# A change to a kernel

A Trainium2 kernel in raw Bass. Each change is traced through the code before it is run; then its result is given, and at the end why.

## The inputs

From the reference program:

~~~python
kernel_name = 'mk_adj_resnorm_d1_adj_r2_44ead8'
_drawn_inputs = setup_inputs
def setup_inputs(seed: int=0):
    np.random.seed(seed)
    _w = jnp.asarray
    def _rec_inputs():
        import jax
        import jax.numpy as jnp
        _gk = jax.random.key(seed)
        x = -1.394e-06 + 0.9999 * jax.random.normal(jax.random.fold_in(_gk, 1), (4096, 256), jnp.float32)
        _a = jax.random.bernoulli(jax.random.fold_in(_gk, 2), 0.000976562, (4096, 4096))
        _a = jnp.logical_or(_a, jnp.swapaxes(_a, -1, -2))
        _a = jnp.logical_or(_a, jnp.eye(4096, dtype=bool))
        adj = _a
        return (x, adj)
    x, adj = _rec_inputs()
    def _L0_gnn_setup():
        import jax, jax.numpy as jnp
        import numpy as np
        import math
        N = 4096
        D_IN = 256
        LOCAL_D = 256
        GLOBAL_D = 256
        key = jax.random.key(seed)
        ks = jax.random.split(key, 16)
        s = 1.0 / math.sqrt(D_IN)
        adj = jax.random.bernoulli(ks[0], 0.01, (N, N))
        adj = adj | jnp.eye(N, dtype=bool)
        return {'adj_matrix': adj, 'x': jax.random.normal(ks[1], (N, D_IN), jnp.float32), 'masked_x': jax.random.normal(ks[2], (N, D_IN), jnp.float32), 'Wlq': jax.random.normal(ks[3], (D_IN, LOCAL_D), jnp.float32) * s, 'Wlk': jax.random.normal(ks[4], (D_IN, LOCAL_D), jnp.float32) * s, 'Wlv': jax.random.normal(ks[5], (D_IN, D_IN), jnp.float32) * s, 'blv': jax.random.normal(ks[6], (D_IN,), jnp.float32) * 0.01, 'Wgq': jax.random.normal(ks[7], (D_IN, GLOBAL_D), jnp.float32) * s, 'Wgk': jax.random.normal(ks[8], (D_IN, GLOBAL_D), jnp.float32) * s, 'Wgv': jax.random.normal(ks[9], (D_IN, D_IN), jnp.float32) * s, 'bgv': jax.random.normal(ks[10], (D_IN,), jnp.float32) * 0.01, 'Wes': jax.random.normal(ks[11], (D_IN, 1), jnp.float32) * s, 'Wev': jax.random.normal(ks[12], (D_IN, D_IN), jnp.float32) * s, 'bev': jax.random.normal(ks[13], (D_IN,), jnp.float32) * 0.01}
    _L0_gnn_all = _L0_gnn_setup()
    _L0_gnn_in = {k: v for k, v in _L0_gnn_all.items() if k in ('masked_x', 'Wlq', 'Wlk', 'Wlv', 'blv', 'Wgq', 'Wgk', 'Wgv', 'bgv', 'Wes', 'Wev', 'bev')}
    del _L0_gnn_all
    return {'x': x, 'adj': adj, 'L0_gnn_masked_x': _L0_gnn_in['masked_x'], 'L0_gnn_Wlq': _L0_gnn_in['Wlq'], 'L0_gnn_Wlk': _L0_gnn_in['Wlk'], 'L0_gnn_Wlv': _L0_gnn_in['Wlv'], 'L0_gnn_blv': _L0_gnn_in['blv'], 'L0_gnn_Wgq': _L0_gnn_in['Wgq'], 'L0_gnn_Wgk': _L0_gnn_in['Wgk'], 'L0_gnn_Wgv': _L0_gnn_in['Wgv'], 'L0_gnn_bgv': _L0_gnn_in['bgv'], 'L0_gnn_Wes': _L0_gnn_in['Wes'], 'L0_gnn_Wev': _L0_gnn_in['Wev'], 'L0_gnn_bev': _L0_gnn_in['bev']}
def setup_inputs(seed=0):
    import zlib
    import numpy as np
    out = dict(_drawn_inputs(seed))
    spreads = {}
    factors = {'L0_gnn_blv': 8.0,
     'L0_gnn_Wgq': 8.0,
     'L0_gnn_Wgk': 8.0,
     'L0_gnn_Wgv': 50.544,
     'L0_gnn_bgv': 64.0,
     'L0_gnn_bev': 64.0}
    for name, (base, spread) in spreads.items():
        noise = np.random.default_rng([zlib.crc32(name.encode()), seed]).standard_normal(out[name].shape)
        drawn = base * np.exp(spread * noise) if base else spread * noise
        out[name] = jnp.asarray(drawn.astype(out[name].dtype))
    for name, factor in factors.items():
        out[name] = (out[name] * factor).astype(out[name].dtype)
    return out
~~~

## The kernel

This version passes the check below.

~~~python
import concourse.bass as bass
from concourse import mybir
from concourse.alu_op_type import AluOpType as ALU
from contextlib import ExitStack
FP32 = mybir.dt.float32
F32R = mybir.dt.float32r
U8 = mybir.dt.uint8
ACT = mybir.ActivationFunctionType
AX = mybir.AxisListType.X
P = 128
N = 4096
D = 256
DC = D // P
KT = N // P
QB = 256
NB = N // QB
QT = QB // P
GK = 4
GW = GK * QB
GB = KT // GK
RING = 11
NG = NB * GB
VW = D + 2
EW = D + 2
ES = 2
EO = D + 4
OW = D + 1
LAG_EXP = 9
LAG_PV = 10
STEPS = NG + LAG_PV
LW = 512
NL = N // LW
SCALE = 1.0 / 16.0
MASKED = -1e9
EPS = 1e-5
def held_apart(eng, count, passed):
    if not isinstance(count, int):
        eng.sem_inc(passed, 1)
def build(nc, x, xT, mxT, mx, mask, w, out):
    ctx = ExitStack()
    with ctx:
        def sb(name, shape, dt, to=ctx):
            return to.enter_context(nc.sbuf_tensor(name, shape, dt))
        def pb(name, shape, to=ctx):
            return to.enter_context(nc.psum_tensor(name, shape, FP32))
        def sem(name):
            return ctx.enter_context(nc.semaphore(name))
        q_dram = nc.dram_tensor("queries", (NB, P, DC, QB), FP32, kind="Internal").ap()
        e_dram = nc.dram_tensor("self_values", (NB, P, QT, EO), FP32, kind="Internal").ap()
        k_hi = sb("k_hi", [P, DC, N], F32R)
        k_lo = sb("k_lo", [P, DC, N], F32R)
        v_hi = sb("v_hi", [P, KT, VW], F32R)
        v_lo = sb("v_lo", [P, KT, D], F32R)
        g_val = sb("g_val", [P, OW], FP32)
        blv = sb("blv", [P, D], FP32)
        ident = sb("ident", [P, P], FP32)
        one = sb("one", [P, 4], FP32)
        consts = sb("consts", [P, 4], FP32)
        q_raw = sb("q_raw", [P, DC, QB], FP32)
        q_in = sb("q_in", [P, 2, 2, DC, QB], F32R)
        mask_in = sb("mask_in", [P, 2, GW], U8)
        q_loaded, q_hi_done, q_split = sem("q_loaded"), sem("q_hi_done"), sem("q_split")
        mask_loaded = [sem("mask_even"), sem("mask_odd")]
        last_stores = prologue(
            nc, sb, pb, sem, xT, mxT, w, mask, q_dram, e_dram, k_hi, k_lo, v_hi, v_lo, g_val, blv, ident, one, consts,
            q_raw, q_in, mask_in, q_loaded, q_hi_done, q_split, mask_loaded)
        attention(
            nc, sb, pb, sem, x, mx, mask, out, q_dram, e_dram, k_hi, k_lo, v_hi, v_lo, g_val, blv, ident, one, consts,
            q_raw, q_in, mask_in, q_loaded, q_hi_done, q_split, mask_loaded, last_stores)
def prologue(nc, sb, pb, sem, xT, mxT, w, mask, q_dram, e_dram, k_hi, k_lo, v_hi, v_lo, g_val, blv, ident, one, consts,
             q_raw, q_in, mask_in, q_loaded, q_hi_done, q_split, mask_loaded):
    WARM = 5
    XS = 4
    AHEAD = 2
    own = ExitStack()
    with own:
        stage = sb("stage", [P, XS, DC, LW], FP32, own)
        with ExitStack() as early:
            wlq, wlk, wgq, wgk, wgv, wlv = (sb(name, [P, DC, D], FP32, early)
                                            for name in ("wlqT", "wlkT", "wgqT", "wgk", "wgv", "wlv"))
        m_lo = [sb(name, [P, DC, LW], F32R, own) for name in ("m_lo_even", "m_lo_odd")]
        m_hi = [sb(name, [P, DC, LW], F32R, own) for name in ("m_hi_odd", "m_hi_even")][::-1]
        wlv_hi = sb("wlv_hi", [P, DC, D], F32R, own)
        wlv_lo = sb("wlv_lo", [P, DC, D], F32R, own)
        wev = sb("wev", [P, DC, EW], FP32, own)
        wev_hi = sb("wev_hi", [P, DC, EW], F32R, own)
        wev_lo = sb("wev_lo", [P, DC, EW], F32R, own)
        mm_hi = sb("mm_hi", [P, DC, D], F32R, own)
        mm_lo = sb("mm_lo", [P, DC, D], F32R, own)
        bev = sb("bev", [P, EW], FP32, own)
        bgv = sb("bgv", [P, D], FP32, own)
        x_sum = sb("x_sum", [P, DC, NL], FP32, own)
        x_bar = sb("x_bar", [P, DC], FP32, own)
        x_wide = sb("x_wide", [P, DC, P], FP32, own)
        g_key = sb("g_key", [P, DC], FP32, own)
        zeros = sb("zeros", [P, D], FP32, own)
        q_out = sb("q_out", [P, DC, LW], FP32, own)
        e_out = sb("e_out", [P, LW // P, EO], FP32, own)
        m_ps = pb("m_ps", [P, DC, D], own)
        v_ps = pb("v_ps", [P, 2, LW // P, D], own)
        q_ps = v_ps[:, 0].rearrange("p (c k) d -> p c (k d)", c=DC)
        e_ps = pb("e_ps", [P, 2, 512], own)
        g_ps = pb("g_ps", [P, 512], own)
        wlv_in, blv_in = sem("wlv_in"), sem("blv_in")
        lqk_in, global_in, self_in = sem("lqk_in"), sem("global_in"), sem("self_in")
        LB = LW // QB
        x_staged = [sem(f"x_staged_{n}") for n in range(XS)]
        first_staged = [sem("first_staged_half_0"), sem("first_staged_half_1")]
        first_summed, bias_moved = sem("first_summed"), sem("bias_moved")
        m_staged = [sem("m_staged_even"), sem("m_staged_odd")]
        tidy = sem("tidy")
        wlv_split, wev_split = sem("wlv_split"), sem("wev_split")
        mm_made, mm_hi_done, mm_split = sem("mm_made"), sem("mm_hi_done"), sem("mm_split")
        key_hi, first_low, key_lo = sem("key_hi"), sem("first_low"), sem("key_lo")
        zeros_made = sem("zeros_made")
        v_made, v_hi_done, v_lo_done = sem("v_made"), sem("v_hi_done"), sem("v_lo_done")
        mean_made, g_key_made, g_key_in = sem("mean_made"), sem("g_key_made"), sem("g_key_in")
        g_score_in, g_val_made, g_val_done = sem("g_score_in"), sem("g_val_made"), sem("g_val_done")
        m_hi_done, m_lo_done = sem("m_hi_done"), sem("m_lo_done")
        q_made, q_taken = sem("q_made"), sem("q_taken")
        e_made, e_done = sem("e_made"), sem("e_done")
        q_stored = [sem(f"q_stored_half_{n}") for n in range(DC)]
        e_stored = [sem(f"e_stored_half_{n}") for n in range(LB)]
        sp_aside = sem("sp_aside")
        LT = LW // P
        HL = NL // 2
        def pieces(eng, body):
            body(0, 0)
            body(1, 1)
            with eng.Fori(1, HL) as u:
                body(2 * u, 0)
                body(2 * u + 1, 1)
        def inner(i):
            return not isinstance(i, int) or i >= 0
        block = own.enter_context(nc.Block())
        @block.sync
        def _(sp):
            rows = "(c p) n -> p c n"
            xs = xT.rearrange("(c p) (l n) -> p l c n", p=P, n=LW)
            ms = mxT.rearrange("(c p) (l n) -> p l c n", p=P, n=LW)
            def wide(name):
                return w[name].rearrange("(a n) -> a n", a=1).broadcast_to([P, D])
            def square(name):
                return w[name].rearrange(rows, p=P)
            for n in range(2):
                half = slice(QB * n, QB * (n + 1))
                sp.dma_start(stage[:, 0, :, half], xs[:, 0, :, half]).then_inc(first_staged[n], 16)
            weights = {3: [(wlq[:], square("WlqT"), lqk_in), (wlk[:], square("WlkT"), lqk_in)],
                       4: [(wgk[:], square("Wgk"), global_in), (wgq[:], square("WgqT"), global_in)],
                       5: [(wgv[:], square("Wgv"), global_in), (wev[:, :, ES:EW], square("Wev"), self_in)],
                       6: [(wev[:, 0, 0:1], w["Wes"][0:P, :], self_in), (wev[:, 1, 0:1], w["Wes"][P:D, :], self_in)],
                       7: [(bgv[:], wide("bgv"), global_in), (bev[:, ES:EW], wide("bev"), self_in), (blv[:], wide("blv"), blv_in)]}
            for i in range(1, NL):
                if i == XS:
                    sp.wait_ge(first_low, 2)
                    sp.wait_ge(first_summed, 1)
                if i > XS:
                    sp.wait_ge(key_lo, i - XS)
                sp.dma_start(stage[:, i % XS], xs[:, i]).then_inc(x_staged[i % XS], 16)
                for to, array, done in weights.get(i, []):
                    sp.dma_start(to, array).then_inc(done, 16)
            def load_m(i, h):
                if inner(i - 2):
                    sp.wait_ge(m_lo_done, i - 1)
                    held_apart(sp, i, sp_aside)
                else:
                    sp.wait_ge(key_lo, NL - XS + h)
                sp.dma_start(stage[:, h], ms[:, bass.ds(i, 1)].squeeze(1)).then_inc(m_staged[h], 16)
            def store(i):
                for n in range(2):
                    sp.wait_ge(q_taken, DC * i + n + 1)
                    held_apart(sp, i, sp_aside)
                    sp.dma_start(q_dram[bass.ds(LB * i, LB), :, n].rearrange("b p n -> p b n"),
                                 q_out[:, n].rearrange("p (b n) -> p b n", n=QB)).then_inc(q_stored[n], 16)
                    sp.wait_ge(e_done, LT * i + QT * (n + 1))
                    held_apart(sp, i, sp_aside)
                    sp.dma_start(e_dram[bass.ds(LB * i + n, 1)].squeeze(0), e_out[:, QT * n:QT * (n + 1)]).then_inc(e_stored[n], 16)
            load_m(0, 0)
            load_m(1, 1)
            with sp.Fori(1, HL) as u:
                for h in range(2):
                    load_m(2 * u + h, h)
                    store(2 * u - 2 + h)
            for n in range(2):
                sp.wait_ge(q_stored[n], 16 * (NL - 2))
            sp.dma_start(q_raw[:], q_dram[0]).then_inc(q_loaded, 16)
            sp.dma_start(mask_in[:, 0], mask[0, 0][:, 0:GW]).then_inc(mask_loaded[0], 16)
            sp.dma_start(mask_in[:, 1], mask[0, 0][:, GW:2 * GW]).then_inc(mask_loaded[1], 16)
            for i in range(NL - 2, NL):
                store(i)
        @block.scalar
        def _(act):
            rows = "(c p) n -> p c n"
            act.dma_start(wlv[:], w["Wlv"].rearrange(rows, p=P)).then_inc(wlv_in, 16)
            def keys_high(i):
                act.wait_ge(x_staged[i % XS], 16 * (i // XS + (i % XS > 0)))
                for c in range(DC):
                    nc.scalar.activation(k_hi[:, c, LW * i:LW * (i + 1)], stage[:, i % XS, c], ACT.Copy,
                                         accum_out=x_sum[:, c, i:i + 1]).then_inc(key_hi, 1)
            def values_high(i):
                act.wait_ge(v_made, i + 1)
                nc.scalar.activation(v_hi[:, LT * i:LT * (i + 1), 0:D], v_ps[:, i % 2], ACT.Copy).then_inc(v_hi_done, 1)
            for n in range(2):
                half = slice(QB * n, QB * (n + 1))
                act.wait_ge(first_staged[n], 16)
                nc.scalar.activation(k_hi[:, :, half], stage[:, 0, :, half], ACT.Copy).then_inc(key_hi, 1)
                if n == 0:
                    act.wait_ge(wlv_in, 16)
                    nc.scalar.activation(wlv_hi[:], wlv[:], ACT.Copy).then_inc(wlv_split, 1)
            for i in range(1, NL):
                keys_high(i)
                if i >= AHEAD:
                    values_high(i - AHEAD)
            act.wait_ge(mm_made, 1)
            nc.scalar.activation(mm_hi[:], m_ps[:], ACT.Copy, scale=SCALE).then_inc(mm_hi_done, 1)
            for i in range(NL - AHEAD, NL - 1):
                values_high(i)
            def rows_high(i, h):
                act.wait_ge(m_staged[h], 8 * (i - h) + 16)
                if inner(i - 2):
                    act.wait_ge(e_made, LT * (i - 1))
                nc.scalar.activation(m_hi[h][:], stage[:, h], ACT.Copy).then_inc(m_hi_done, 1)
            def take_queries(i, c, before=True):
                act.wait_ge(q_made, DC * i + c + 1)
                if before:
                    act.wait_ge(q_stored[c], 16 * i)
                nc.scalar.activation(q_out[:, c], q_ps[:, c], ACT.Copy).then_inc(q_taken, 1)
            rows_high(0, 0)
            act.wait_ge(g_score_in, 1)
            act.wait_ge(self_in, 64)
            nc.scalar.activation(wev_hi[:], wev[:], ACT.Copy).then_inc(wev_split, 1)
            values_high(NL - 1)
            act.wait_ge(g_val_made, 1)
            rows_high(1, 1)
            for i in range(2):
                for c in range(DC):
                    take_queries(i, c, i > 0)
                rows_high(i + 2, i)
            with act.Fori(1, HL - 1) as u:
                for h in range(2):
                    for c in range(DC):
                        take_queries(2 * u + h, c)
                    rows_high(2 * u + 2 + h, h)
            for c in range(DC):
                take_queries(NL - 2, c)
            act.wait_ge(q_loaded, 16)
            nc.scalar.activation(q_in[:, 0, 0], q_raw[:], ACT.Copy).then_inc(q_hi_done, 1)
            for c in range(DC):
                take_queries(NL - 1, c)
        @block.gpsimd
        def _(pool):
            nc.gpsimd.memset(one[:], 1.0).then_inc(tidy, 1)
            nc.gpsimd.memset(consts[:], -0.5).then_inc(tidy, 1)
            nc.gpsimd.memset(bev[:, 0:ES], 0.0).then_inc(tidy, 1)
            nc.gpsimd.memset(e_out[:, :, EW:EO], 1.0).then_inc(tidy, 1)
            nc.gpsimd.memset(g_val[:, D:OW], 1.0).then_inc(tidy, 1)
            nc.gpsimd.memset(ident[:], 1.0).then_inc(tidy, 1)
            pool.wait_ge(tidy, 6)
            nc.gpsimd.affine_select(ident[:], ident[:], [[-1, P]], ALU.is_equal, 0.0, base=0,
                                    channel_multiplier=1).then_inc(tidy, 1)
        @block.vector
        def _(dve):
            nc.vector.memset(zeros[:], 0.0).then_inc(zeros_made, 1)
            dve.wait_ge(tidy, 7)
            nc.vector.tensor_copy(v_hi[:, :, D:VW], one[:, 0:2].unsqueeze(1).broadcast_to([P, KT, 2])).then_inc(tidy, 1)
            for n in range(2):
                half = slice(QB * n, QB * (n + 1))
                dve.wait_ge(key_hi, n + 1)
                nc.vector.tensor_tensor(k_lo[:, :, half], stage[:, 0, :, half], k_hi[:, :, half], ALU.subtract).then_inc(first_low, 1)
                if n == 0:
                    dve.wait_ge(wlv_in, 16)
                    dve.wait_ge(wlv_split, 1)
                    nc.vector.tensor_tensor(wlv_lo[:], wlv[:], wlv_hi[:], ALU.subtract).then_inc(wlv_split, 1)
            nc.vector.tensor_reduce(x_sum[:, :, 0], stage[:, 0], AX, ALU.add).then_inc(first_summed, 1)
            def keys_low(i):
                dve.wait_ge(key_hi, DC * (i + 1))
                at = slice(LW * i, LW * (i + 1))
                nc.vector.tensor_tensor(k_lo[:, :, at], stage[:, i % XS], k_hi[:, :, at], ALU.subtract).then_inc(key_lo, 1)
            def values_low(i):
                dve.wait_ge(v_hi_done, i + 1)
                at = slice(LT * i, LT * (i + 1))
                nc.vector.tensor_tensor(v_lo[:, at], v_ps[:, i % 2], v_hi[:, at, 0:D], ALU.subtract).then_inc(v_lo_done, 1)
            def rows_low(i, h):
                dve.wait_ge(m_hi_done, i + 1)
                if inner(i - 2):
                    dve.wait_ge(e_made, LT * (i - 1))
                nc.vector.tensor_tensor(m_lo[h][:], stage[:, h], m_hi[h][:], ALU.subtract).then_inc(m_lo_done, 1)
            for i in range(1, NL - 1):
                keys_low(i)
                if i >= AHEAD:
                    values_low(i - AHEAD)
            keys_low(NL - 1)
            dve.wait_ge(first_summed, 1)
            nc.vector.tensor_reduce(x_bar[:], x_sum[:], AX, ALU.add).then_inc(mean_made, 1)
            dve.wait_ge(mean_made, 1)
            nc.vector.tensor_scalar(x_bar[:], x_bar[:], 1.0 / N, None, ALU.mult).then_inc(mean_made, 1)
            dve.wait_ge(mean_made, 2)
            nc.vector.tensor_copy(x_wide[:], x_bar[:].unsqueeze(2).broadcast_to([P, DC, P])).then_inc(mean_made, 1)
            values_low(NL - 1 - AHEAD)
            dve.wait_ge(mm_hi_done, 1)
            nc.vector.scalar_tensor_tensor(mm_lo[:], m_ps[:], SCALE, mm_hi[:], ALU.mult, ALU.subtract).then_inc(mm_split, 1)
            for i in range(NL - AHEAD, NL - 1):
                values_low(i)
            dve.wait_ge(g_key_made, 1)
            nc.vector.tensor_copy(g_key[:], g_ps[:, 0:DC]).then_inc(g_key_in, 1)
            rows_low(0, 0)
            dve.wait_ge(g_val_made, 1)
            dve.wait_ge(self_in, 64)
            nc.vector.tensor_scalar(wev[:, :, 1:2], g_ps[:, 2:2 + DC].unsqueeze(2), SCALE, None,
                                    ALU.mult).then_inc(g_score_in, 1)
            dve.wait_ge(wev_split, 1)
            dve.wait_ge(g_score_in, 1)
            nc.vector.tensor_tensor(wev_lo[:], wev[:], wev_hi[:], ALU.subtract).then_inc(wev_split, 1)
            values_low(NL - 1)
            dve.wait_ge(blv_in, 16)
            dve.wait_ge(global_in, 64)
            nc.vector.tensor_tensor(bev[:, ES:EW], bev[:, ES:EW], blv[:], ALU.subtract).then_inc(bias_moved, 1)
            nc.vector.tensor_tensor(bgv[:], bgv[:], blv[:], ALU.subtract).then_inc(bias_moved, 1)
            rows_low(1, 1)
            dve.wait_ge(bias_moved, 2)
            nc.vector.tensor_tensor(g_val[:, 0:D], g_ps[:, 16:16 + D], bgv[:], ALU.add).then_inc(g_val_done, 1)
            def self_bias(i, before=True):
                for t in range(LT):
                    dve.wait_ge(e_made, LT * i + t + 1)
                    if before and t % QT == 0:
                        dve.wait_ge(e_stored[t // QT], 16 * i)
                    nc.vector.tensor_tensor(e_out[:, t, 0:EW], e_ps[:, t % 2, 0:EW], bev[:], ALU.add).then_inc(e_done, 1)
            self_bias(0, False)
            rows_low(2, 0)
            self_bias(1)
            rows_low(3, 1)
            with dve.Fori(1, HL - 1) as u:
                for h in range(2):
                    self_bias(2 * u + h)
                    rows_low(2 * u + 2 + h, h)
            self_bias(NL - 2)
            dve.wait_ge(q_hi_done, 1)
            nc.vector.tensor_tensor(q_in[:, 0, 1], q_raw[:], q_in[:, 0, 0], ALU.subtract).then_inc(q_split, 1)
            self_bias(NL - 1)
        @block.tensor
        def _(pe):
            def product(out, hi, lo, rhs_hi, rhs_lo):
                steps = [(c, a, b) for c in range(DC) for a, b in ((hi, rhs_hi), (hi, rhs_lo), (lo, rhs_hi))]
                for n, (c, a, b) in enumerate(steps):
                    last = nc.tensor.matmul(out, a(c), b(c), start=(n == 0), stop=(n == len(steps) - 1))
                return last
            def values(i, tiles):
                if 0 in tiles:
                    if i:
                        pe.wait_ge(key_lo, i)
                    if i > 1:
                        pe.wait_ge(v_lo_done, i - 1)
                for k in tiles:
                    if i == 0 and k % 2 == 0:
                        pe.wait_ge(first_low, k // 2 + 1)
                    at = slice((LT * i + k) * P, (LT * i + k + 1) * P)
                    last = product(v_ps[:, i % 2, k], lambda c: k_hi[:, c, at], lambda c: k_lo[:, c, at],
                                   lambda c: wlv_hi[:, c], lambda c: wlv_lo[:, c])
                if LT - 1 in tiles:
                    last.then_inc(v_made, 1)
            pe.wait_ge(zeros_made, 1)
            for n in range(WARM):
                nc.tensor.matmul(g_ps[:, D:2 * D], zeros[:, 0:P], zeros[:], start=True, stop=True)
            pe.wait_ge(wlv_split, 2)
            for i in range(NL - 3):
                values(i, range(LT))
            pe.wait_ge(lqk_in, 32)
            for i in range(DC):
                for c in range(DC):
                    last = nc.tensor.matmul(m_ps[:, i], wlq[:, c, P * i:P * (i + 1)], wlk[:, c],
                                            start=(c == 0), stop=(c == DC - 1))
            last.then_inc(mm_made, 1)
            values(NL - 3, range(LT))
            values(NL - 2, range(LT))
            pe.wait_ge(mean_made, 2)
            pe.wait_ge(global_in, 64)
            for j in range(DC):
                for c in range(DC):
                    last = nc.tensor.matmul(g_ps[:, j:j + 1], wgk[:, c, P * j:P * (j + 1)], x_bar[:, c:c + 1],
                                            start=(c == 0), stop=(c == DC - 1))
            last.then_inc(g_key_made, 1)
            values(NL - 1, range(LT // 2))
            pe.wait_ge(g_key_in, 1)
            for j in range(DC):
                for c in range(DC):
                    last = nc.tensor.matmul(g_ps[:, 2 + j:3 + j], wgq[:, c, P * j:P * (j + 1)], g_key[:, c:c + 1],
                                            start=(c == 0), stop=(c == DC - 1))
            pe.wait_ge(mean_made, 3)
            for c in range(DC):
                last = nc.tensor.matmul(g_ps[:, 16:16 + D], x_wide[:, c], wgv[:, c], start=(c == 0), stop=(c == DC - 1))
            last.then_inc(g_val_made, 1)
            values(NL - 1, range(LT // 2, LT))
            pe.wait_ge(mm_split, 1)
            pe.wait_ge(v_lo_done, NL - 1)
            def queries(i, h, j):
                if j == 0:
                    pe.wait_ge(m_hi_done, i + 1)
                    pe.wait_ge(m_lo_done, i + 1)
                if inner(i - 1):
                    pe.wait_ge(q_taken, DC * (i - 1) + j + 1)
                at = slice(P * j, P * (j + 1))
                product(q_ps[:, j], lambda c: mm_hi[:, c, at], lambda c: mm_lo[:, c, at],
                        lambda c: m_hi[h][:, c], lambda c: m_lo[h][:, c]).then_inc(q_made, 1)
            def self_values(i, h, t):
                at = slice(P * t, P * (t + 1))
                if inner(i - 1) or t >= 2:
                    pe.wait_ge(e_done, LT * i + t - 1)
                product(e_ps[:, t % 2, 0:EW], lambda c: m_hi[h][:, c, at], lambda c: m_lo[h][:, c, at],
                        lambda c: wev_hi[:, c], lambda c: wev_lo[:, c]).then_inc(e_made, 1)
            def body(i, h):
                for j in range(DC):
                    queries(i, h, j)
                    if inner(i - 1):
                        for t in range(2 * j, 2 * j + 2):
                            self_values(i, h, t)
                if not inner(i - 1):
                    pe.wait_ge(wev_split, 2)
                    for t in range(LT):
                        self_values(i, h, t)
            pieces(pe, body)
    return [(done, 16 * NL) for done in q_stored + e_stored]
def attention(nc, sb, pb, sem, x, mx, mask, out, q_dram, e_dram, k_hi, k_lo, v_hi, v_lo, g_val, blv, ident, one, consts,
              q_raw, q_in, mask_in, q_loaded, q_hi_done, q_split, mask_loaded, last_stores):
    with ExitStack() as early:
        ring = sb("ring", [P, RING, GW], FP32, early)
    p_lo = sb("p_lo", [P, RING, GW], F32R)
    p_hi = sb("p_hi", [P, 2, GW], F32R)
    top = sb("top", [P, GW], FP32)
    total = sb("total", [P, QT, OW], FP32)
    e_in = sb("e_in", [P, QT, EO], FP32)
    mx_in = sb("mx_in", [P, QT, D], FP32)
    y_rows = sb("y_rows", [P, QT, D], FP32)
    tops = sb("tops", [P, 2, QT, 3], FP32)
    neg_max = sb("neg_max", [P, QT], FP32)
    part_w = sb("part_w", [P, QT, 3], FP32)
    rden = sb("rden", [P, QT], FP32)
    stats = sb("stats", [P, QT, 6], FP32)
    mean_var = sb("mean_var", [P, QT, 2], FP32)
    var_eps = sb("var_eps", [P, QT], FP32)
    rstd = sb("rstd", [P, QT], FP32)
    shift = sb("shift", [P, QT], FP32)
    s_ps = pb("s_ps", [P, 2, GW])
    o_ps = pb("o_ps", [P, QT, 512])
    turned = pb("turned", [P, 512])
    spread = pb("spread", [P, 512])
    mx_loaded, e_loaded, x_loaded, y_stored = sem("mx_loaded"), sem("e_loaded"), sem("x_loaded"), sem("y_stored")
    scores_ready, pv_done = sem("scores_ready"), sem("pv_done")
    slot_filled, masked, shifted = sem("slot_filled"), sem("masked"), sem("shifted")
    top_steps, top_turned, max_found, max_spread = sem("top_steps"), sem("top_turned"), sem("max_found"), sem("max_spread")
    exp_done, hi_ready = sem("exp_done"), sem("hi_ready")
    lo_ready = [sem("lo_even"), sem("lo_odd")]
    part_taken, part_added, self_made, base_made = sem("part_taken"), sem("part_added"), sem("self_made"), sem("base_made")
    tops_full, negmax_made, part_w_ready = sem("tops_full"), sem("negmax_made"), sem("part_w_ready")
    bias_added, rden_made, merged = sem("bias_added"), sem("rden_made"), sem("merged")
    y_ready, stat_steps = sem("y_ready"), sem("stat_steps")
    rstd_steps, shift_ready, normed = sem("rstd_steps"), sem("shift_ready"), sem("normed")
    TOPS = GB + 1
    STAT = 2 * QT
    def first_of(t, n):
        return (t - n) // GB if t >= n and (t - n) % GB == 0 and (t - n) // GB < NB else None
    rows = "(b t p) d -> b p t d"
    x_rows, mx_rows, out_rows = (a.rearrange(rows, t=QT, p=P) for a in (x, mx, out))
    block = nc.Block()
    with block:
        @block.sync
        def _(sp):
            for done, count in last_stores:
                sp.wait_ge(done, count)
            def mask_group(g):
                if g < NG:
                    b, j = divmod(g, GB)
                    sp.wait_ge(masked, g - 1)
                    sp.dma_start(mask_in[:, g % 2], mask[b, j // 2][:, GW * (j % 2):GW * (j % 2 + 1)]).then_inc(mask_loaded[g % 2], 16)
            def rows_in(e):
                if e > 0:
                    sp.wait_ge(merged, QT * e)
                sp.dma_start(mx_in[:], mx_rows[e]).then_inc(mx_loaded, 16)
            def x_in(e):
                if e > 0:
                    sp.wait_ge(y_stored, 16 * e)
                sp.dma_start(y_rows[:], x_rows[e]).then_inc(x_loaded, 16)
            for b in range(NB + 3):
                mask_group(GB * b + 2)
                if 0 <= b - 3 < NB:
                    sp.wait_ge(normed, QT * (b - 2))
                    sp.dma_start(out_rows[b - 3], y_rows[:]).then_inc(y_stored, 16)
                if b + 1 < NB:
                    sp.wait_ge(q_split, b + 1)
                    sp.dma_start(q_raw[:], q_dram[b + 1]).then_inc(q_loaded, 16)
                mask_group(GB * b + 3)
                if 0 <= b - 2 < NB:
                    x_in(b - 2)
                mask_group(GB * b + 4)
                if 0 <= b - 1 < NB:
                    if b > 1:
                        sp.wait_ge(part_added, b - 1)
                    sp.dma_start(e_in[:], e_dram[b - 1]).then_inc(e_loaded, 16)
                mask_group(GB * b + 5)
                if 0 <= b - 1 < NB:
                    rows_in(b - 1)
                for j in range(6, GB + 2):
                    mask_group(GB * b + j)
            sp.wait_ge(y_stored, 16 * NB)
        @block.tensor
        def _(pe):
            def scores(g):
                b, j = divmod(g, GB)
                if j == 0:
                    pe.wait_ge(q_split, b + 1)
                if g > 1:
                    pe.wait_ge(masked, g - 1)
                for k in range(GK):
                    tile = GK * j + k
                    at = slice(P * tile, P * (tile + 1))
                    steps = [(c, a, h) for c in range(DC) for a, h in ((k_hi, 0), (k_hi, 1), (k_lo, 0))]
                    for n, (c, a, h) in enumerate(steps):
                        last = nc.tensor.matmul(s_ps[:, j % 2, QB * k:QB * (k + 1)], a[:, c, at], q_in[:, b % 2, h, c],
                                                start=(n == 0), stop=(n == len(steps) - 1))
                last.then_inc(scores_ready, 1)
            def turn_top(c):
                pe.wait_ge(top_steps, TOPS * (c + 1))
                for t in range(QT):
                    last = nc.tensor.transpose(turned[:, P * t:P * (t + 1)], top[:, P * t:P * (t + 1)], ident[:])
                last.then_inc(top_turned, 1)
            def spread_max(c):
                pe.wait_ge(max_found, c + 1)
                if c > 0:
                    pe.wait_ge(shifted, GB * c)
                for t in range(QT):
                    own = tops[:, c % 2, t, 0:1].broadcast_to([P, P])
                    last = nc.tensor.transpose(spread[:, P * t:P * (t + 1)], own, ident[:])
                last.then_inc(max_spread, 1)
            def weigh(p, half):
                c, i = divmod(p, GB)
                if half == 0:
                    pe.wait_ge(lo_ready[p % 2], p // 2 + 1)
                    if i == 0 and c > 0:
                        pe.wait_ge(part_taken, QT * c)
                for k in range(GK // 2 * half, GK // 2 * (half + 1)):
                    tile = GK * (p % GB) + k
                    for t in range(QT):
                        o = o_ps[:, t]
                        at = slice(QB * k + P * t, QB * k + P * (t + 1))
                        first = i == 0 and k == 0
                        final = i == GB - 1 and k == GK - 1
                        nc.tensor.matmul(o[:, 0:VW], p_hi[:, p % 2, at], v_hi[:, tile], start=first, stop=False)
                        nc.tensor.matmul(o[:, 0:D], p_hi[:, p % 2, at], v_lo[:, tile], start=False, stop=False)
                        last = nc.tensor.matmul(o[:, 0:VW], p_lo[:, p % RING, at], v_hi[:, tile], start=False, stop=final)
                if half == 1:
                    last.then_inc(pv_done, 1)
            for t in range(STEPS):
                if t < NG:
                    scores(t)
                chunk = t // GB - 1 if t % GB == 0 and 0 < t <= NG else None
                if chunk is not None:
                    turn_top(chunk)
                if t >= LAG_PV:
                    weigh(t - LAG_PV, 0)
                if chunk is not None:
                    spread_max(chunk)
                if t >= LAG_PV:
                    weigh(t - LAG_PV, 1)
        @block.vector
        def _(dve):
            def mask_scores(g):
                j = g % GB
                dve.wait_ge(scores_ready, g + 1)
                dve.wait_ge(slot_filled, g + 1)
                dve.wait_ge(mask_loaded[g % 2], 16 * (g // 2 + 1))
                nc.vector.copy_predicated(ring[:, g % RING], mask_in[:, g % 2],
                                          s_ps[:, j % 2]).then_inc(masked, 1)
            def running_max(g):
                c, i = divmod(g, GB)
                dve.wait_ge(masked, g + 1)
                if g == 1:
                    for done, count in last_stores:
                        dve.wait_ge(done, count)
                if i == 1:
                    nc.vector.tensor_tensor(top[:], ring[:, (g - 1) % RING], ring[:, g % RING], ALU.max).then_inc(top_steps, 1)
                else:
                    dve.wait_ge(top_steps, TOPS * c + i - 1)
                    nc.vector.tensor_tensor(top[:], top[:], ring[:, g % RING], ALU.max).then_inc(top_steps, 1)
            def fold_max(c):
                dve.wait_ge(top_steps, TOPS * c + GB - 1)
                nc.vector.tensor_tensor(top[:, 0:2 * QB], top[:, 0:2 * QB], top[:, 2 * QB:4 * QB],
                                        ALU.max).then_inc(top_steps, 1)
                dve.wait_ge(top_steps, TOPS * c + GB)
                nc.vector.tensor_tensor(top[:, 0:QB], top[:, 0:QB], top[:, QB:2 * QB], ALU.max).then_inc(top_steps, 1)
            def find_max(c):
                dve.wait_ge(top_turned, c + 1)
                nc.vector.tensor_reduce(tops[:, c % 2, :, 0], turned[:, 0:QB].rearrange("p (t k) -> p t k", t=QT),
                                        AX, ALU.max).then_inc(max_found, 1)
            def shift_scores(g):
                c, i = divmod(g, GB)
                if i == 0:
                    dve.wait_ge(max_spread, c + 1)
                s = ring[:, g % RING].rearrange("p (k q) -> p k q", q=QB)
                m = spread[:, 0:QB].unsqueeze(1).broadcast_to([P, GK, QB])
                nc.vector.tensor_tensor(s, s, m, ALU.subtract).then_inc(shifted, 1)
            def low_parts(g):
                dve.wait_ge(hi_ready, g + 1)
                nc.vector.tensor_tensor(p_lo[:, g % RING], ring[:, g % RING], p_hi[:, 1], ALU.subtract).then_inc(lo_ready[1], 1)
            def row_max(e):
                at = tops[:, e % 2]
                dve.wait_ge(e_loaded, 16 * (e + 1))
                nc.vector.tensor_copy(at[:, :, 1:3], e_in[:, :, 0:ES]).then_inc(tops_full, 1)
                dve.wait_ge(tops_full, e + 1)
                dve.wait_ge(max_found, e + 1)
                if e > 0:
                    dve.wait_ge(part_w_ready, QT * e)
                nc.vector.tensor_reduce(neg_max[:], at, AX, ALU.max, negate=True).then_inc(negmax_made, 1)
            def base(e):
                dve.wait_ge(self_made, QT * (e + 1))
                for t in range(QT):
                    nc.vector.scalar_tensor_tensor(e_in[:, t, ES:ES + OW], g_val[:], part_w[:, t, 2:3], e_in[:, t, ES:ES + OW],
                                                   ALU.mult, ALU.add).then_inc(base_made, 1)
            def add_part(c):
                dve.wait_ge(part_taken, QT * (c + 1))
                dve.wait_ge(base_made, QT * (c + 1))
                nc.vector.tensor_tensor(total[:], total[:], e_in[:, :, ES:ES + OW], ALU.add).then_inc(part_added, 1)
            def add_bias(e):
                dve.wait_ge(part_added, e + 1)
                for t in range(QT):
                    nc.vector.scalar_tensor_tensor(total[:, t, 0:D], blv[:], total[:, t, D:OW], total[:, t, 0:D],
                                                   ALU.mult, ALU.add).then_inc(bias_added, 1)
            def merge(e):
                add_bias(e)
                nc.vector.reciprocal(rden[:], total[:, :, D]).then_inc(rden_made, 1)
                dve.wait_ge(bias_added, QT * (e + 1))
                dve.wait_ge(rden_made, e + 1)
                dve.wait_ge(mx_loaded, 16 * (e + 1))
                for t in range(QT):
                    nc.vector.scalar_tensor_tensor(total[:, t, 0:D], total[:, t, 0:D], rden[:, t:t + 1], mx_in[:, t],
                                                   ALU.mult, ALU.max).then_inc(merged, 1)
            def moments(e):
                dve.wait_ge(merged, QT * (e + 1))
                dve.wait_ge(x_loaded, 16 * (e + 1))
                nc.vector.tensor_tensor(total[:, :, 0:D], total[:, :, 0:D], y_rows[:], ALU.add).then_inc(y_ready, 1)
                dve.wait_ge(y_ready, e + 1)
                for t in range(QT):
                    nc.vector.bn_stats(stats[:, t], total[:, t, 0:D]).then_inc(stat_steps, 1)
                dve.wait_ge(stat_steps, STAT * e + QT)
                if e > 0:
                    dve.wait_ge(rstd_steps, 2 * e)
                for t in range(QT):
                    nc.vector.bn_aggr(mean_var[:, t], stats[:, t]).then_inc(stat_steps, 1)
            def norm_shift(e):
                dve.wait_ge(stat_steps, STAT * (e + 1))
                dve.wait_ge(rstd_steps, 2 * (e + 1))
                if e > 0:
                    dve.wait_ge(normed, QT * e)
                nc.vector.scalar_tensor_tensor(shift[:], mean_var[:, :, 0], -1.0, rstd[:], ALU.mult, ALU.mult).then_inc(shift_ready, 1)
            for t in range(STEPS + 8):
                i = t % GB
                if i == 0 and 0 < t <= NG:
                    find_max(t // GB - 1)
                if t < NG:
                    mask_scores(t)
                    if i == GB - 1:
                        running_max(t)
                        fold_max(t // GB)
                if GB <= t < NG + GB:
                    shift_scores(t - GB)
                if LAG_EXP <= t < NG + LAG_EXP and (t - LAG_EXP) % 2 == 1:
                    low_parts(t - LAG_EXP)
                if t < NG and 0 < i < GB - 1:
                    running_max(t)
                if (e := first_of(t, GB + 9)) is not None:
                    base(e)
                if (e := first_of(t, GB + 11)) is not None:
                    add_part(e)
                    merge(e)
                if (e := first_of(t, GB + 13)) is not None:
                    moments(e)
                if (e := first_of(t, GB + 5)) is not None:
                    row_max(e)
                if (e := first_of(t, GB + 15)) is not None:
                    norm_shift(e)
        @block.scalar
        def _(act):
            def queries_high(b):
                act.wait_ge(q_loaded, 16 * (b + 1))
                if b > 1:
                    act.wait_ge(scores_ready, GB * (b - 1))
                nc.scalar.activation(q_in[:, b % 2, 0], q_raw[:], ACT.Copy).then_inc(q_hi_done, 1)
            def exponentials(g):
                act.wait_ge(shifted, g + 1)
                nc.scalar.activation(ring[:, g % RING], ring[:, g % RING], ACT.Exp).then_inc(exp_done, 1)
                act.wait_ge(exp_done, g + 1)
                if g > 1:
                    act.wait_ge(pv_done, g - 1)
                nc.scalar.activation(p_hi[:, g % 2], ring[:, g % RING], ACT.Copy).then_inc(hi_ready, 1)
            def part_weights(e):
                act.wait_ge(negmax_made, e + 1)
                if e > 0:
                    act.wait_ge(base_made, QT * e)
                    act.wait_ge(part_taken, QT * e)
                for t in range(QT):
                    nc.scalar.activation(part_w[:, t], tops[:, e % 2, t], ACT.Exp, bias=neg_max[:, t:t + 1]).then_inc(part_w_ready, 1)
            def self_part(e):
                act.wait_ge(part_w_ready, QT * (e + 1))
                for t in range(QT):
                    own = e_in[:, t, ES:ES + OW]
                    nc.scalar.activation(own, own, ACT.Copy, scale=part_w[:, t, 1:2]).then_inc(self_made, 1)
            def take_part(c):
                act.wait_ge(pv_done, GB * (c + 1))
                act.wait_ge(part_w_ready, QT * (c + 1))
                if c > 0:
                    act.wait_ge(normed, QT * c)
                for t in range(QT):
                    nc.scalar.activation(total[:, t], o_ps[:, t, 0:OW], ACT.Copy,
                                         scale=part_w[:, t, 0:1]).then_inc(part_taken, 1)
            def normalise(e):
                act.wait_ge(shift_ready, e + 1)
                for t in range(QT):
                    nc.scalar.activation(y_rows[:, t], total[:, t, 0:D], ACT.Identity, bias=shift[:, t:t + 1],
                                         scale=rstd[:, t:t + 1]).then_inc(normed, 1)
            for t in range(STEPS + 8):
                if (e := first_of(t, GB + LAG_PV)) is not None:
                    take_part(e)
                if LAG_EXP <= t < NG + LAG_EXP:
                    exponentials(t - LAG_EXP)
                if (e := first_of(t, GB + 6)) is not None:
                    part_weights(e)
                    self_part(e)
                if (e := first_of(t, GB + 16)) is not None:
                    normalise(e)
                if t % GB == 4 and t // GB + 1 < NB:
                    queries_high(t // GB + 1)
        @block.gpsimd
        def _(pool):
            def fill(slot):
                nc.gpsimd.memset(ring[:, slot], MASKED).then_inc(slot_filled, 1)
            def queries_low(b):
                pool.wait_ge(q_hi_done, b + 1)
                nc.gpsimd.tensor_tensor(q_in[:, b % 2, 1], q_raw[:], q_in[:, b % 2, 0], ALU.subtract).then_inc(q_split, 1)
            def low_parts(g):
                pool.wait_ge(hi_ready, g + 1)
                nc.gpsimd.tensor_tensor(p_lo[:, g % RING], ring[:, g % RING], p_hi[:, 0], ALU.subtract).then_inc(lo_ready[0], 1)
            def refill(g):
                if g + RING < NG:
                    pool.wait_ge(pv_done, g + 1)
                    fill(g % RING)
            def inverse_std(e):
                pool.wait_ge(stat_steps, STAT * (e + 1))
                if e > 0:
                    pool.wait_ge(normed, QT * e)
                nc.gpsimd.tensor_scalar(var_eps[:], mean_var[:, :, 1], EPS, 1.0, ALU.add, ALU.mult).then_inc(rstd_steps, 1)
                pool.wait_ge(rstd_steps, 2 * e + 1)
                nc.gpsimd.tensor_tensor(rstd[:], var_eps[:], consts[:, 0:2], ALU.pow).then_inc(rstd_steps, 1)
            for slot in range(RING):
                fill(slot)
            for t in range(STEPS + 8):
                if LAG_PV < t <= NG + LAG_PV:
                    refill(t - LAG_PV - 1)
                if LAG_EXP <= t < NG + LAG_EXP and (t - LAG_EXP) % 2 == 0:
                    low_parts(t - LAG_EXP)
                if t % GB == 6 and t // GB + 1 < NB:
                    queries_low(t // GB + 1)
                if (e := first_of(t, GB + 14)) is not None:
                    inverse_std(e)
def kernel(**inputs):
    import numpy as np
    import concourse.bacc as bacc
    from concourse.bass_utils import run_bass_kernel_spmd
    nc = bacc.Bacc("TRN2", target_bir_lowering=False, num_devices=1)
    arrays = {}
    def given(name, a):
        a = np.ascontiguousarray(a)
        arrays["in_" + name] = a
        return nc.dram_tensor("in_" + name, a.shape, mybir.dt.from_np(a.dtype), kind="ExternalInput").ap()
    x = np.asarray(inputs["x"])
    mx = np.asarray(inputs["L0_gnn_masked_x"])
    adj = np.asarray(inputs["adj"])
    mask = adj.T.reshape(GB // 2, 2 * GK, P, NB, QB).transpose(3, 0, 2, 1, 4).reshape(NB, GB // 2, P, 2 * GW)
    w = {}
    for name in ("Wlv", "blv", "Wgk", "Wgv", "bgv", "Wes", "Wev", "bev"):
        w[name] = given(name, np.asarray(inputs["L0_gnn_" + name]))
    for name in ("Wlq", "Wlk", "Wgq"):
        w[name + "T"] = given(name + "T", np.asarray(inputs["L0_gnn_" + name]).T)
    args = [given("x", x), given("xT", x.T), given("mxT", mx.T), given("mx", mx), given("mask", mask)]
    out = nc.dram_tensor("result", (N, D), FP32, kind="ExternalOutput").ap()
    build(nc, *args, w, out)
    r = run_bass_kernel_spmd(nc, [arrays], core_ids=[0])
    return r.results[0]["result"]
~~~

## The check

Each version is built for the chip and then run in the instruction-level simulator with its race detector on. The run must end, and the outputs must be finite and agree with the reference within bounds. A version can fail by a data race, a semaphore race, a deadlock, NaN or inf, wrong values, a read of memory that it has not written, or a refusal by the build. The simulator fills memory that was never written with NaN and refuses most reads of bytes that still belong to an earlier tile.

## Change 1, to the kernel above

~~~diff
--- before.py
+++ after.py
@@ -111,7 +111,8 @@
         tidy = sem("tidy")
         wlv_split, wev_split = sem("wlv_split"), sem("wev_split")
         mm_made, mm_hi_done, mm_split = sem("mm_made"), sem("mm_hi_done"), sem("mm_split")
-        key_hi, first_low, key_lo = sem("key_hi"), sem("first_low"), sem("key_lo")
+        key_hi, first_low = sem("key_hi"), sem("first_low")
+        key_lo, far_key_lo = sem("key_lo"), sem("far_key_lo")
         zeros_made = sem("zeros_made")
         v_made, v_hi_done, v_lo_done = sem("v_made"), sem("v_hi_done"), sem("v_lo_done")
         mean_made, g_key_made, g_key_in = sem("mean_made"), sem("g_key_made"), sem("g_key_in")
@@ -156,6 +157,7 @@
                     sp.wait_ge(first_summed, 1)
                 if i > XS:
                     sp.wait_ge(key_lo, i - XS)
+                    sp.wait_ge(far_key_lo, i - XS)
                 sp.dma_start(stage[:, i % XS], xs[:, i]).then_inc(x_staged[i % XS], 16)
                 for to, array, done in weights.get(i, []):
                     sp.dma_start(to, array).then_inc(done, 16)
@@ -165,6 +167,7 @@
                     held_apart(sp, i, sp_aside)
                 else:
                     sp.wait_ge(key_lo, NL - XS + h)
+                    sp.wait_ge(far_key_lo, NL - XS + h)
                 sp.dma_start(stage[:, h], ms[:, bass.ds(i, 1)].squeeze(1)).then_inc(m_staged[h], 16)
             def store(i):
                 for n in range(2):
@@ -258,6 +261,10 @@
             pool.wait_ge(tidy, 6)
             nc.gpsimd.affine_select(ident[:], ident[:], [[-1, P]], ALU.is_equal, 0.0, base=0,
                                     channel_multiplier=1).then_inc(tidy, 1)
+            for i in range(1, NL):
+                pool.wait_ge(key_hi, DC * (i + 1))
+                at = slice(LW * i, LW * (i + 1))
+                nc.gpsimd.tensor_tensor(k_lo[:, 1, at], stage[:, i % XS, 1], k_hi[:, 1, at], ALU.subtract).then_inc(far_key_lo, 1)
         @block.vector
         def _(dve):
             nc.vector.memset(zeros[:], 0.0).then_inc(zeros_made, 1)
@@ -273,9 +280,9 @@
                     nc.vector.tensor_tensor(wlv_lo[:], wlv[:], wlv_hi[:], ALU.subtract).then_inc(wlv_split, 1)
             nc.vector.tensor_reduce(x_sum[:, :, 0], stage[:, 0], AX, ALU.add).then_inc(first_summed, 1)
             def keys_low(i):
-                dve.wait_ge(key_hi, DC * (i + 1))
+                dve.wait_ge(key_hi, DC * i + 1)
                 at = slice(LW * i, LW * (i + 1))
-                nc.vector.tensor_tensor(k_lo[:, :, at], stage[:, i % XS], k_hi[:, :, at], ALU.subtract).then_inc(key_lo, 1)
+                nc.vector.tensor_tensor(k_lo[:, 0, at], stage[:, i % XS, 0], k_hi[:, 0, at], ALU.subtract).then_inc(key_lo, 1)
             def values_low(i):
                 dve.wait_ge(v_hi_done, i + 1)
                 at = slice(LT * i, LT * (i + 1))
@@ -348,6 +355,7 @@
                 if 0 in tiles:
                     if i:
                         pe.wait_ge(key_lo, i)
+                        pe.wait_ge(far_key_lo, i)
                     if i > 1:
                         pe.wait_ge(v_lo_done, i - 1)
                 for k in tiles:
~~~

### Trace

1. The hunks in order.
 - Semaphores: `key_hi, first_low` are regrouped and `far_key_lo` is added beside `key_lo`.
 - Sync, x loads: `wait_ge(far_key_lo, i - XS)` is added for i > 4. This guards `stage` slots.
 - Sync, `load_m`: `wait_ge(far_key_lo, NL - XS + h)` is added for h = 0, 1.
 - GpSimd: seven `tensor_tensor` subtracts are added, i = 1..7, on the c = 1 half of `k_lo`, `stage` and `k_hi`.
 - Vector `keys_low`: the wait drops from `DC * (i + 1)` to `DC * i + 1`, and the operands narrow to the c = 0 half.
 - Tensor `values`: `wait_ge(far_key_lo, i)` is added.

2. Counts of `key_hi`. Piece 0 gives two increments, one per column half, so the value is 2. `keys_high(i)` adds one after c = 0 and one after c = 1. For i = 1 these reach 3 and 4, for i = 4 they reach 9 and 10, and for i = 7 they reach 15 and 16. Vector now waits for 3, 9 and 15, and GpSimd waits for 4, 10 and 16. All increments come from ScalarE, whose queue is strict FIFO according to the Trainium skill's overview of PSUM, and each is attached to its engine instruction. Value 2i + 1 therefore means that c = 0 of piece i has completed, and the narrowed subtract reads `k_hi[:, 0, at]` only after it was written.

3. Is every byte of `k_lo` still written? Piece 0 is written whole by Vector, in two halves counted by `first_low`. For i = 1..7, Vector writes c = 0 and GpSimd writes c = 1, on disjoint columns of the free dimension. `range(1, NL)` on GpSimd gives 7 increments. Vector runs `keys_low` for 1..6 and then 7, also 7 increments. Coverage is complete.

4. Is the GpSimd instruction legal? `stage`, `k_hi` and `k_lo` are all in SBUF, each operand is [128, 512], and no operand is in PSUM. The output dtype is F32R from FP32 and F32R inputs, the same combination as `queries_low`. All start at partition 0. Its inputs are written by SP's DMA and by ScalarE; `key_hi` at 2i + 2 follows the `x_staged` wait in `keys_high`, so both inputs are ordered before the read. The neighbour before it, `affine_select`, touches `ident` only, which starts at partition 0 as well, so no core-to-core hazard arises between the two Pool instructions.

5. Can a `stage` slot be overwritten too early? At i = 5, SP waits for `key_lo` >= 1 and `far_key_lo` >= 1, which means piece 1 was read by both subtracts. At i = 7 both must be 3. ScalarE's reads of the slot precede those subtracts, through `key_hi`: c = 1 through GpSimd, c = 0 through Vector. i = 4 reloads slot 0 after `first_low` 2 and `first_summed` 1, unchanged; the GpSimd loop never reads piece 0. `load_m(0, 0)` waits for 4 on both and `load_m(1, 1)` for 5 on both, so pieces 4 and 5 are fully read. This closes.

6. Tensor. `values(1)` waits for 1 on both semaphores and `values(7)` for 7 on both. `k_hi` c = 1 is ordered through `far_key_lo`, and c = 0 through `key_lo`. No unordered matmul operand appears here. Can a cycle form? GpSimd waits only on `key_hi`, ScalarE waits on `x_staged` and `v_made`, and SP waits on subtracts at least three pieces back. `values_high(i - 2)` follows `keys_high(i)`, so `v_made` for the older piece needs only older subtracts. No cycle is visible. The first GpSimd wait comes after `tidy` has been brought to 7 by `affine_select`, so Vector's `wait_ge(tidy, 7)` is not delayed.

7. What else relied on the old Vector wait? `keys_high` also writes `accum_out=x_sum[:, c, i:i + 1]`. The reader is `nc.vector.tensor_reduce(x_bar[:], x_sum[:], AX, ALU.add)`, over both c and all eight i. Columns for i = 0 are written by Vector itself and covered by `first_summed` 1. The other 14 come from ScalarE, and the only evidence of them on Vector is `key_hi`. Before the change, `keys_low(NL - 1)` waited for 2 * 8 = 16, so `x_sum[:, 1, 7]` was complete. Now that wait is 2 * 7 + 1 = 15.

8. Does another wait cover the sixteenth increment before the reduce? Between `keys_low(7)` and the reduce stands only `dve.wait_ge(first_summed, 1)`, met long before. Earlier, at i = 6, `values_low(4)` waits for `v_hi_done` >= 5. On ScalarE, `values_high(4)` is issued in the i = 6 trip, ahead of `keys_high(7)`, so it says nothing about piece 7. `values_low(5)`, whose `v_hi_done` 6 would follow `keys_high(7)`, comes after the reduce on Vector. `far_key_lo` is never waited on by Vector. Nothing orders ScalarE's write of `x_sum[:, 1, 7]` with Vector's read.

9. How do the two run in time? After increment 15, ScalarE runs the c = 1 activation over 512 elements, about 186 + 0.833 * 512 = 613 ns by the Trainium skill's page on ScalarE, plus any accumulator cost. Vector starts a 512-element fp32 `tensor_tensor`, about (512 + 151) / 0.96 = 691 ns by its page on VectorE, and then the reduce. The two finish close together. The read may land on either side, and timing does not supply an order. Should it land early, it meets a column of `x_sum` never written; should it land late, the value is right by luck.

10. Remaining places. The second wait on Vector before `x_bar` is scaled concerns `mean_made` only. `stage[:, h]`, `m_hi` and `m_lo` depend on `m_staged`, `m_hi_done` and `e_made`, unchanged. The overlays of `m_lo` on `wlqT` and its neighbours are ordered by `g_key_made` and `g_val_made`, untouched. Each semaphore has a single engine raising it, and all new waits are on growing counts, so no semaphore race is seen. In the attention part `k_lo` is read after the prologue's block has ended.

11. Weighing. The split of `k_lo` itself is sound on coverage, slots and legality. The weakened wait on Vector also served the column sums, and the last c = 1 sum is now unordered with the reduce that forms `x_bar`. The missing order exists on every schedule, so a race detector should report a data race on `x_sum`. A read of an unwritten column, or NaN from it, is the second possibility and depends on the near tie of step 9. The forecast is a data race.

Verdict before the run: it fails with a data race (chance of passing: 5 in 100).

### Result

The version failed with a data race.

~~~text
RaceCondition: Single-core race (core 0)
READ(x_sum) without proper synchronization with prior op WRITE(x_sum) which is Activation instruction #23, but this READ is only synchronized with Activation instructions through #22.
Prior Instruction I-255 : ACT Activation out=[dt.float32r@k_hi_set+7680:[[8192, 128], [1, 512]], dt.float32@x_sum_set+15:[[16, 128], [1, 1]]] in=[dt.float32@stage_set+3584:[[4096, 128], [1, 512]], 0, 1, 0] func=ActivationFunctionType.Copy  update:S[key_hi]++1
Current Instruction I-419 : DVE TensorReduce wait:S[first_summed]>=1 out=[dt.float32@x_bar_set:[[2, 128], [1, 2]]] in=[dt.float32@x_sum_set:[[16, 128], [8, 2], [1, 8]]] op=AluOpType.add axis=AxisListType.X  update:S[mean_made]++1
~~~

## Trying a fix

Steps 7 and 8 already found this fault. The write at `x_sum_set+15`, in I-255, is `x_sum[:, 1, 7]`, paired with `k_hi_set+7680`; I-419 is the reduce into `x_bar`. The reduce needs its own wait for all sixteen `key_hi` increments, leaving the narrowed `keys_low` wait alone.

~~~diff
--- before.py
+++ after.py
@@ -299,4 +299,5 @@
             keys_low(NL - 1)
             dve.wait_ge(first_summed, 1)
+            dve.wait_ge(key_hi, DC * NL)
             nc.vector.tensor_reduce(x_bar[:], x_sum[:], AX, ALU.add).then_inc(mean_made, 1)
             dve.wait_ge(mean_made, 1)
~~~

`key_hi` ends at 2 + 7 * 2 = 16, which is `DC * NL`, so the reduce follows every ScalarE column sum. `keys_high(7)` needs only `x_staged`, whose load waits for 3 on both subtract counts, and follows `values_high(4)`, which needs no Vector work after the reduce. No cycle arises. The GpSimd subtracts have covered slots and readers. A fault hidden behind the first one is the remaining risk, and it looks small. Chance of passing: 94 in 100.

The patched version passed the check.

The run confirms that the one added wait clears the race and that no second fault was hidden behind it in the simulator; the patched version was not run on a chip. The patch cures the fault: the reduce now follows all sixteen `key_hi` increments. The split stays whole, including the lower wait in `keys_low`. The reduce gives up an early start. Raising the wait of `keys_low(7)` alone back to 16 would also supply the order.

## Why change 1 failed

The deciding rule is in the Trainium skill's overview: engines run in parallel and are ordered only through semaphores. Before the change, `keys_low(NL - 1)` waited for `DC * (i + 1)` = 16 on Vector's own queue just ahead of the reduce, so one wait covered both `k_hi` and the sums. A chip could also read the column early, giving a wrong mean. Whether its timing would do so is not run.

The trace in hindsight. The forecast was right. Steps 7 and 8 decided it, and what they say of the last sum, `x_sum[:, 1, 7]`, holds. Step 7 is too broad where it calls `key_hi` the only evidence on Vector of all fourteen ScalarE columns: `values_low(4)` waits for `v_hi_done` >= 5, and ScalarE raises that count after `keys_high(6)`, so that wait covers the sums of pieces 1 to 6 as well. It does not cover piece 7, as step 8 says.

Step 10 is false where it says "Each semaphore has a single engine raising it". `tidy` is raised by GpSimd and Vector, `wlv_split` and `wev_split` by ScalarE and Vector, and `q_split` by Vector in the prologue and GpSimd in the attention part. The semaphores in the new or altered waits, `key_hi`, `key_lo` and `far_key_lo`, do have one raiser each.

Step 6 is too broad where it says that GpSimd waits only on `key_hi` and that its first wait follows `affine_select`: its first wait is `pool.wait_ge(tidy, 6)`, before `affine_select`. Both statements hold for the added loop, and the forecast does not depend on them.

The early-or-late question of step 9 rests on timing estimates, and the result does not settle which value would be read on a chip. The pass of the patched version in the simulator supports steps 3 to 6 on the split of `k_lo`.

To carry over. When a wait on a producer is lowered, here because a subtract was split and its operand narrowed, list every later access that relied on the old count, on that queue or through its semaphores. Include accesses to the producer's second outputs, such as `accum_out`, and check that another wait still orders each one.
